# Final combine of routed and shared expert outputs: block sums and block ends redistributed across the Vector, GpSimd, Tensor, Scalar and Sync engines

A Trainium2 kernel in raw Bass, reviewed for correctness before it was run.

## The reference

~~~python
import numpy as np
import jax
import jax.numpy as jnp
def _softmax(x, axis=-1):
    return jax.nn.softmax(x, axis=axis)
def _gelu(x):
    return jax.nn.gelu(x, approximate=True)
def _silu(x):
    return jax.nn.silu(x)
def _sigmoid(x):
    return jax.nn.sigmoid(x)
def _layernorm(x, axis=-1, eps=1e-05):
    m = jnp.mean(x, axis=axis, keepdims=True)
    v = jnp.var(x, axis=axis, keepdims=True)
    return (x - m) / jnp.sqrt(v + eps)
def _scatter_add(tgt, idx, src, axis=0):
    return tgt.at[idx].add(src)
def _segment_sum(src, seg, n):
    return jax.ops.segment_sum(src, seg, n)
kernel_name = 'mk_adaln_d1_jaxref_r8_71baa8'
def setup_inputs(seed: int=0):
    np.random.seed(seed)
    _w = jnp.asarray
    def _L0_attn_setup():
        import jax, jax.numpy as jnp
        import numpy as np
        HIDDEN = 256
        KEY = 256
        EPS = 1e-05
        key = jax.random.key(seed)
        k1, k2, k3 = jax.random.split(key, 3)
        B, S = (4, 256)
        x = jax.random.normal(k1, (B, S, HIDDEN), dtype=jnp.float32)
        bq = 1.0 / np.sqrt(HIDDEN)
        qkv = jax.random.uniform(k2, (HIDDEN, KEY * 3), minval=-bq, maxval=bq, dtype=jnp.float32)
        bo = 1.0 / np.sqrt(KEY)
        o_proj = jax.random.uniform(k3, (KEY, HIDDEN), minval=-bo, maxval=bo, dtype=jnp.float32)
        gamma = jnp.ones((HIDDEN,), dtype=jnp.float32)
        beta = jnp.zeros((HIDDEN,), dtype=jnp.float32)
        return {'x': x, 'qkv': qkv, 'o_proj': o_proj, 'gamma': gamma, 'beta': beta}
    _L0_attn_in = _L0_attn_setup()
    def _L0_ffn_setup():
        import jax, jax.numpy as jnp
        import numpy as np
        TOP_K = 4
        key = jax.random.key(seed)
        ks = jax.random.split(key, 8)
        B, S, D, E, H, HS = (2, 256, 256, 16, 128, 512)
        scaled = lambda k, shape, fan: jax.random.normal(k, shape, jnp.float32) * fan ** (-0.5)
        return {'x': jax.random.normal(ks[0], (B, S, D), jnp.float32), 'w_router': scaled(ks[1], (D, E), D), 'we1': scaled(ks[2], (E, D, H), D), 'we3': scaled(ks[3], (E, D, H), D), 'we2': scaled(ks[4], (E, H, D), H), 'ws1': scaled(ks[5], (D, HS), D), 'ws3': scaled(ks[6], (D, HS), D), 'ws2': scaled(ks[7], (HS, D), HS)}
    _L0_ffn_in = _L0_ffn_setup()
    _L0_c = _w((lambda *s: np.random.randn(*s).astype(np.float32) * 0.05)(2, 256))
    _L0_wmod = _w((lambda *s: np.random.randn(*s).astype(np.float32) * 0.05)(256, 6 * 256) * 256 ** (-0.5))
    _d = {'L0_attn_x': _L0_attn_in['x'], 'L0_attn_qkv': _L0_attn_in['qkv'], 'L0_attn_o_proj': _L0_attn_in['o_proj'], 'L0_attn_gamma': _L0_attn_in['gamma'], 'L0_attn_beta': _L0_attn_in['beta'], 'L0_ffn_w_router': _L0_ffn_in['w_router'], 'L0_ffn_we1': _L0_ffn_in['we1'], 'L0_ffn_we3': _L0_ffn_in['we3'], 'L0_ffn_we2': _L0_ffn_in['we2'], 'L0_ffn_ws1': _L0_ffn_in['ws1'], 'L0_ffn_ws3': _L0_ffn_in['ws3'], 'L0_ffn_ws2': _L0_ffn_in['ws2'], 'L0_c': _L0_c, 'L0_wmod': _L0_wmod}
    _x0 = _d['L0_attn_x']
    _d['L0_attn_x'] = jax.random.normal(jax.random.fold_in(jax.random.key(seed), 1), (2, 1024, 256), dtype=_x0.dtype)
    del _x0
    return _d
def reference(L0_attn_x, L0_attn_qkv, L0_attn_o_proj, L0_attn_gamma, L0_attn_beta, L0_ffn_w_router, L0_ffn_we1, L0_ffn_we3, L0_ffn_we2, L0_ffn_ws1, L0_ffn_ws3, L0_ffn_ws2, L0_c, L0_wmod):
    def _L0_attn_ref(x, qkv, o_proj, gamma, beta):
        import jax, jax.numpy as jnp
        import numpy as np
        HIDDEN = 256
        KEY = 256
        EPS = 1e-05
        residual = x
        mu = jnp.mean(x, axis=-1, keepdims=True)
        var = jnp.mean((x - mu) ** 2, axis=-1, keepdims=True)
        x_norm = (x - mu) / jnp.sqrt(var + EPS) * gamma + beta
        q = x_norm @ qkv[:, :KEY]
        k = x_norm @ qkv[:, KEY:2 * KEY]
        v = x_norm @ qkv[:, 2 * KEY:]
        scale = 1.0 / jnp.sqrt(jnp.float32(KEY))
        scores = jnp.einsum('bsk,btk->bst', q, k) * scale
        S_len = x.shape[1]
        causal = jnp.tril(jnp.ones((S_len, S_len), dtype=bool))
        scores = jnp.where(causal[None], scores, -jnp.inf)
        attn = jax.nn.softmax(scores, axis=-1)
        out = attn @ v
        out = out @ o_proj
        return out + residual
    def _L0_ffn_ref(x, w_router, we1, we3, we2, ws1, ws3, ws2):
        import jax, jax.numpy as jnp
        import numpy as np
        TOP_K = 4
        B, S, D = x.shape
        T = B * S
        E = w_router.shape[1]
        xt = x.reshape(T, D)
        probs = jax.nn.softmax(xt @ w_router, axis=-1)
        top_w, top_i = jax.lax.top_k(probs, TOP_K)
        top_w = top_w / jnp.sum(top_w, axis=-1, keepdims=True)
        cw = jnp.zeros((T, E), xt.dtype).at[jnp.arange(T)[:, None], top_i].add(top_w)
        g = jax.nn.silu(jnp.einsum('td,edh->teh', xt, we1)) * jnp.einsum('td,edh->teh', xt, we3)
        g = g * cw[:, :, None]
        moe_out = jnp.einsum('teh,ehd->td', g, we2)
        shared = jax.nn.silu(xt @ ws1) * (xt @ ws3) @ ws2
        k = TOP_K
        out = shared / (k + 1) + moe_out * (k / (k + 1))
        return out.reshape(B, S, D)
    x = L0_attn_x
    mod = (_silu(L0_c) @ L0_wmod).reshape(L0_c.shape[0], 6, 1, -1)
    sa, ca, ga, sb, cb, gb = (mod[:, 0], mod[:, 1], mod[:, 2], mod[:, 3], mod[:, 4], mod[:, 5])
    ga = (2 * (ga >= 0) - 1) * jnp.maximum(jnp.abs(ga), 0.25)
    gb = (2 * (gb >= 0) - 1) * jnp.maximum(jnp.abs(gb), 0.25)
    h = _layernorm(x, axis=-1) * (1 + ca) + sa
    x = x + ga * _L0_attn_ref(h, L0_attn_qkv, L0_attn_o_proj, L0_attn_gamma, L0_attn_beta)
    h = _layernorm(x, axis=-1) * (1 + cb) + sb
    x = x + gb * _L0_ffn_ref(h, L0_ffn_w_router, L0_ffn_we1, L0_ffn_we3, L0_ffn_we2, L0_ffn_ws1, L0_ffn_ws3, L0_ffn_ws2)
    return x
_drawn_inputs = setup_inputs
def setup_inputs(seed=0):
    import zlib
    import numpy as np
    out = dict(_drawn_inputs(seed))
    spreads = {'L0_attn_gamma': (1.0, 0.6), 'L0_attn_beta': (0.0, 0.8)}
    factors = {'L0_attn_qkv': 5.127,
     'L0_attn_o_proj': 5.288,
     'L0_ffn_w_router': 3.585,
     'L0_ffn_we1': 3.366,
     'L0_ffn_we3': 3.273,
     'L0_ffn_we2': 3.227,
     'L0_ffn_ws1': 7.321,
     'L0_ffn_ws3': 6.899,
     'L0_ffn_ws2': 6.845}
    for name, (base, spread) in spreads.items():
        noise = np.random.default_rng([zlib.crc32(name.encode()), seed]).standard_normal(out[name].shape)
        drawn = base * np.exp(spread * noise) if base else spread * noise
        out[name] = jnp.asarray(drawn.astype(out[name].dtype))
    for name, factor in factors.items():
        out[name] = (out[name] * factor).astype(out[name].dtype)
    return out
~~~

## The kernel before

This version passed the check below.

Parts that the change does not touch are left out, as marked.

~~~python
from contextlib import ExitStack
import concourse.bass as bass
from concourse import mybir
F32 = mybir.dt.float32
F32R = mybir.dt.float32r
I32 = mybir.dt.int32
U32 = mybir.dt.uint32
ALU = mybir.AluOpType
ACT = mybir.ActivationFunctionType
AX = mybir.AxisListType
PE_ENGINE, SP_ENGINE, DVE_ENGINE = mybir.EngineType.PE, mybir.EngineType.SP, mybir.EngineType.DVE
P = 128
D = 256
DC = D // P
B, S = 2, 1024
T = B * S
NT = S // P
TILES = B * NT
E = 16
TOPK = 4
H = 128
HS = 512
SH = HS // H
EX = SH + E
TB = 512
NB = T // TB
BT = TB // P
EPS = 1e-5
BANK = 512
MASKED = -1e30
GATE_FLOOR = 0.25
WX = 3 * D
# ... lines 33 to 37 left out
FIRST = -5
LAST = TILES
KEY_SLOTS = NT + 2
ROW = D + 2 * E
CAP = T
XG_ROWS = E * CAP + P
NTL = (T * TOPK - E) // P + E + 1
NPAIR = NTL // 2
UNITS_SH = NB * SH
RING = 4
Y_ROWS = T * (TOPK + 1) + 2 * RING * P
LOADS = ((0, 4), (7, 12), (4, 7), (12, 16))
LOAD_OF = {e: n for n, (first, end) in enumerate(LOADS) for e in range(first, end)}
def tiles_of(n):
    return range(1 if n == NPAIR - 1 else 2)
def loads_of(n):
    return sum(len(tiles_of(m)) for m in range(n % RING, n + 1, RING))
def products(n):
    return sum(1 + len(tiles_of(m)) for m in range(n + 1))
OWN = 6
RINGED = NPAIR - OWN
def own_loads():
    return sum(len(tiles_of(n)) for n in range(RINGED, NPAIR))
OWN_BEHIND = {5 + 3 * m: RINGED + m for m in range(OWN)}
def kept(n):
    return sum(len(tiles_of(m)) for m in range(n + 1))
TAIL = 3
def slot_of(t):
    return t if t < KEY_SLOTS else t - KEY_SLOTS
def key_runs(first, end):
    runs = []
    for t in range(first, end):
        if runs and slot_of(t) == runs[-1][1] + runs[-1][2]:
            runs[-1][2] += 1
        else:
            runs.append([t - first, slot_of(t), 1])
    return runs
def units_of(t):
    row, i = divmod(t, NT)
    first = row * UNITS + (i if i < BT else BT + 2 * (i - BT))
    return [(first + n // BT, n, min(BT, i + 1 - n)) for n in range(0, i + 1, BT)]
UNITS = BT + 2 * (NT - BT)
PT_RING = 3
def tile_of_unit(u):
    row, v = divmod(u, UNITS)
    return row * NT + (v if v < BT else BT + (v - BT) // 2)
NG = TILES // BT
SENDS = {9: 4, 10: 4, 11: 4, 12: 4, 13: 4, 14: 4, 15: 4, 16: 4}
RANKED_AT = (7, 11, 15)
RESIDUAL_BY_VECTOR = 12
def norms_of(s):
    if s < 0:
        ahead = [[(n, t)] for n, t in ((1, s + 5), (2, s + 4)) if t >= 0]
        return ahead[::-1] if s == -3 else ahead
    later = ((1, s + 4), (2, s + 3)) if s > 0 else ()
    group = [(n, t) for n, t in (*later, (3, s - 2)) if 0 <= t < TILES]
    return [group] if group else []
POWERS = {}
for _group in (g for s in range(FIRST, LAST + 2) for g in norms_of(s)):
# ... lines 97 to 101 left out
UNITS_FIRST = 12
QUERY_FIRST = {1: 3, 2: 3, 3: 1}
def adaln_block(nc, x, qkv, o_proj, gamma, beta, w_router, we1, we3, we2, ws1, ws3, ws2, c_in, wmod, out):
    xg = nc.dram_tensor("xg_rows", (XG_ROWS, ROW), F32, kind="Internal").ap()
    yb = nc.dram_tensor("y_rows", (Y_ROWS, D), F32, kind="Internal").ap()
    ctx = ExitStack()
    with ctx:
        def sem(name):
            return ctx.enter_context(nc.semaphore(name))
        ORIGIN = (nc.sbuf_base + 31) // 32 * 32
        A, Bq, C, X1, HR = 0, 15360, 32768, 40960, 45056
        MISC = 49664
# ... lines 114 to 138 left out
        SCR = A + 13824
# ... lines 140 to 182 left out
        MARKS = free[0]
# ... lines 184 to 234 left out
        KS = KEY_SLOTS * P
        V_HI, Q_HI, V_LO, Q_LO = 0, KEY_SLOTS * D, KEY_SLOTS * D + 2 * D, 2 * KEY_SLOTS * D + 2 * D
# ... lines 237 to 256 left out
        ps = ctx.enter_context(nc.psum_tensor("ps", [P, 8, BANK], F32))
# ... lines 258 to 264 left out
        LG_AT, RANK_AT, COUNT_AT = D, D + 4 * E, D + 8 * E
# ... lines 266 to 284 left out
        s_wqk_hi, s_wqk_lo, s_wvo_hi, s_wvo_lo = (sem(n) for n in ("wqk_hi", "wqk_lo", "wvo_hi", "wvo_lo"))
        tl = {n: sem("t_" + n) for n in (
            "bn1", "stat1", "u", "h", "bn2", "stat2", "xlo", "negmax", "vqlo", "ptlo", "rinv", "x1", "bn3", "stat3",
            "hlo",
            "shift2", "shift3", "rmul", "resid", "z2", "h2row", "lg",
            "xT", "vq", "scores", "pT", "h2T", "pv",
            "xn", "xf", "xhi", "exp", "vqhi", "pthi", "h2f", "hhi")}
        s_veps, s_rstd = sem("variance_eps"), sem("inverse_std")
        s_q, s_qhi, s_qlo = (sem(n) for n in ("query_mm", "query_hi", "query_lo"))
        def inverted(eng, n, t):
            eng.wait_ge(s_rstd, POWERS[n, t])
        def done(eng, stage_, t):
            if t >= 0:
                eng.wait_ge(tl[stage_], t + 1)
        s_rt, s_shifted, s_rexp, s_lg_mm, s_rank_read = (sem(n) for n in (
            "router_chain", "shifted", "router_exp", "last_logits_mm", "rank_read"))
        s_chosen, s_carry, s_rank_mm, s_slots, s_tv, s_places_mm, s_places = (sem(n) for n in (
            "chosen", "carry", "rank_mm", "slots", "tile_values", "places_mm", "places"))
        s_empty, s_regions, s_ones2 = sem("empty_row"), sem("empty_regions"), sem("router_const")
        s_sent = sem("rows_sent")
        s_whi_s, s_wlo_s, s_whi_r, s_wlo_r = (sem(n) for n in (
            "w_hi_shared", "w_lo_shared", "w_hi_routed", "w_lo_routed"))
        s_ab, s_y, s_silu, s_g, s_gated, s_shared = (sem(n) for n in (
            "gate_up_mm", "down_mm", "silu", "g", "shared_gated", "shared_added"))
        s_xs = [sem(f"xs_loaded{n}") for n in range(RING)]
        s_own, s_kept = sem("own_places_loaded"), sem("ends_kept")
        s_back = [sem(f"y_sent{n}") for n in range(RING)]
        s_rxT, s_rxhi, s_rxlo, s_rgu, s_rsilu, s_rg, s_rgT, s_rghi, s_rglo, s_rdown, s_ry = (sem("r_" + n) for n in (
            "xT", "xhi", "xlo", "gate_up", "silu", "g", "gT", "ghi", "glo", "down", "y"))
        s_yin = [[sem(f"y_in{k}_{b}") for b in range(NB)] for k in (1, 2, 3)]
        s_mark_const, s_marks = sem("mark_const"), sem("marks")
        s_sum, s_scaled, s_done = sem("sums"), sem("rows_scaled"), sem("tiles_done")
        x_t = x.rearrange("b (i p) d -> b i p d", p=P)
        out_t = out.rearrange("b (i p) d -> (b i) p d", p=P)
        def load_routed(eng, first, end, sem_):
            for c in range(DC):
                rows = slice(c * P, (c + 1) * P)
                for w, to in ((we1, w1_at(c)), (we3, w3_at(c))):
                    eng.dma_start(w_raw_r[:, first:end, to:to + H],
                                  w[first:end, rows, :].rearrange("e p h -> p e h")).then_inc(sem_, 16)
            eng.dma_start(w_raw_r[:, first:end, W2:WX], we2[first:end].rearrange("e p d -> p e d")).then_inc(sem_, 16)
        def rows_of(n):
            if n < RINGED:
                return [xs[:, n % RING, i, :] for i in tiles_of(n)]
            return [xs_own[2 * (n - RINGED) + i][:] for i in tiles_of(n)]
        def rows_loaded(eng, n):
            if n < RINGED:
                eng.wait_ge(s_xs[n % RING], 16 * loads_of(n))
            else:
                eng.wait_ge(s_own, 16 * own_loads())
        def whole(b):
            return [m[:, b * BT:(b + 1) * BT, :] for m in y_in]
        block = ctx.enter_context(nc.Block())
        @block.sync
        def _(sp):
# ... lines 340 to 381 left out
            done(sp, "xlo", TILES - 1)
            sp.wait_ge(s_gb, 1)
            for n, (first, end) in enumerate(LOADS):
                if n == 2:
# ... lines 386 to 399 left out
            for n in range(RINGED):
# ... lines 401 to 406 left out
                load_rows(n, place[2 * (n % 8):2 * (n % 8) + 2], s_xs[n % RING])
                if n in OWN_BEHIND:
                    m = OWN_BEHIND[n]
                    sp.load(own_place, places[0:1, 2 * m:2 * m + 2])
                    if m == RINGED:
                        sp.wait_ge(s_y, UNITS_FIRST)
                        sp.wait_ge(s_shared, UNITS_FIRST // SH)
                    load_rows(m, own_place, s_own)
            for k in range(TOPK):
                for r in range(RING):
                    sp.wait_ge(s_back[r], counts[k][r])
                for b in (3, 0, 1, 2):
                    first = (1 + k) * T + b * TB
                    sp.dma_start(whole(b)[k], yb[first:first + TB, :].rearrange("(p t) d -> p t d", t=BT)
                                 ).then_inc(s_yin[max(k, 1) - 1][b], 16)
            for b in range(NB - 1):
                sp.wait_ge(s_done, b + 1)
                for t in range(b * BT, (b + 1) * BT):
                    sp.dma_start(out_t[t], x1[:, t, :]).then_inc(s_out, 16)
            for i in range(2):
                sp.wait_ge(s_done, NB + i)
                for t in range((2 * NB - 2 + i) * BT // 2, (2 * NB - 1 + i) * BT // 2):
                    sp.dma_start(out_t[t], x1[:, t, :]).then_inc(s_out, 16)
            for r in range(RING):
                sp.wait_ge(s_back[r], 16 * loads_of(NPAIR - RING + r))
            sp.wait_ge(s_out, 16 * TILES)
        @block.gpsimd
        def _(pool):
            nc.gpsimd.memset(eps[:], EPS).then_inc(s_eps, 1)
            nc.gpsimd.memset(ident[:], 1.0).then_inc(s_const, 1)
            nc.gpsimd.memset(mask_raw[:], 0.0).then_inc(s_const, 1)
            nc.gpsimd.memset(minus_half[:], -0.5).then_inc(s_const, 1)
            pool.wait_ge(s_const, 3)
            pool.wait_ge(s_eps, 1)
            nc.gpsimd.affine_select(out=ident[:], in_=ident[:], compare_op=ALU.is_equal, fill=0.0, base=0,
                                    pattern=[[-1, P]], channel_multiplier=1).then_inc(s_const, 1)
            nc.gpsimd.affine_select(out=mask_raw[:], in_=mask_raw[:], compare_op=ALU.is_ge, fill=MASKED,
                                    base=0, pattern=[[-1, P]], channel_multiplier=1).then_inc(s_const, 1)
            nc.gpsimd.memset(empty[:], 0.0).then_inc(s_empty, 1)
            def router_constants():
                nc.gpsimd.memset(ones[:], 1.0).then_inc(s_ones2, 1)
                nc.gpsimd.memset(earlier[:], 1.0).then_inc(s_ones2, 1)
                nc.gpsimd.memset(carry[:], 0.0).then_inc(s_ones2, 1)
                nc.gpsimd.memset(reset_e[:], 1.0).then_inc(s_ones2, 1)
                pool.wait_ge(s_ones2, 4)
                nc.gpsimd.memset(reset_e[:, :, 0:1], 0.0).then_inc(s_ones2, 1)
                nc.gpsimd.affine_select(out=earlier[:], in_=earlier[:], compare_op=ALU.is_ge, fill=0.0, base=-1,
                                        pattern=[[1, P]], channel_multiplier=-1).then_inc(s_ones2, 1)
                nc.gpsimd.iota(tok_at[:].rearrange("p (b t) -> p b t", t=BT), pattern=[[TB, NB], [1, BT]], base=0,
                               channel_multiplier=BT,
                               allow_small_or_imprecise_dtypes=True).then_inc(s_ones2, 1)
                nc.gpsimd.iota(region[:], pattern=[[CAP, E]], base=0, channel_multiplier=0,
                               allow_small_or_imprecise_dtypes=True).then_inc(s_ones2, 1)
                nc.gpsimd.iota(steps[:], pattern=[[P, E]], base=0, channel_multiplier=0,
                               allow_small_or_imprecise_dtypes=True).then_inc(s_ones2, 1)
                nc.gpsimd.iota(spare[:], pattern=[[0, NTL // (2 * RING)], [P, 2 * RING]], base=T * (TOPK + 1),
                               channel_multiplier=1, allow_small_or_imprecise_dtypes=True).then_inc(s_ones2, 1)
                nc.gpsimd.iota(lane[:], pattern=[[0, 1]], base=0, channel_multiplier=1,
                               allow_small_or_imprecise_dtypes=True).then_inc(s_ones2, 1)
            READ_BY = {1: "h", 2: "xn", 3: "z2"}
            def inverse_std(group):
# ... lines 468 to 472 left out
                wide = (P, len(group))
                nc.gpsimd.tensor_tensor(v, mv[:, norms, j, 1], eps[:].broadcast_to(wide), ALU.add).then_inc(s_veps, 1)
                pool.wait_ge(s_veps, count)
                for n, t in group:
                    done(pool, READ_BY[n], t - 4)
                nc.gpsimd.tensor_tensor(r, v, minus_half[:].broadcast_to(wide), ALU.pow).then_inc(s_rstd, 1)
            def mean_shift(n, t):
                j = place_of(n, t)
# ... lines 481 to 484 left out
            def residual(t):
                done(pool, "h", t)
                if t % NT == 0:
                    pool.wait_ge(s_ga, t // NT + 1)
                nc.gpsimd.tensor_tensor(x1[:, t, :], h[:, t % 2, :], mod_a[:, t // NT, 2 * D:3 * D], ALU.mult
                                        ).then_inc(tl["rmul"], 1)
# ... lines 491 to 493 left out
            sent = [0]
            def send(count):
                for n in range(sent[0], sent[0] + count):
                    t, k = divmod(n, TOPK)
                    if n == 0:
                        pool.wait_ge(s_regions, 16 * 5)
                    if k == 0:
                        done(pool, "h2row", t)
                        pool.wait_ge(s_slots, t // BT + 1)
                    nc.gpsimd.indirect_dma_start(
                        out=xg, out_offset=bass.IndirectOffsetOnAxis(ap=slot_u[:, t, k:k + 1].bitcast(U32), axis=0),
                        in_=hrow[:, t, :], in_offset=None).then_inc(s_sent, 16)
                sent[0] += count
            for s in range(FIRST, LAST + 2):
                if -3 < s < 0:
                    residual(s + 3)
                for m, group in enumerate(norms_of(s)):
                    if s == -3 and m == 1:
                        residual(0)
                    inverse_std(group)
                    for n, t in reversed(group):
                        if n > 1:
                            mean_shift(n, t)
                if 0 <= s and s + 3 < RESIDUAL_BY_VECTOR:
                    residual(s + 3)
                if s == 3:
                    router_constants()
                send(SENDS.get(s, 0))
            done(pool, "scores", TILES - 1)
            nc.gpsimd.iota(first_of[:, 0, :].rearrange("p (r n) -> p r n", r=RING),
                           pattern=[[2, RING], [2 * RING, NPAIR // RING]], base=0, channel_multiplier=0,
                           allow_small_or_imprecise_dtypes=True).then_inc(s_mark_const, 1)
            for r in range(RING):
                nc.gpsimd.memset(sent_all[:, :, r:r + 1], 16.0 * loads_of(NPAIR - RING + r)).then_inc(s_mark_const, 1)
            send(TILES * TOPK - sent[0])
            for n in range(NPAIR):
                r = n % RING
                pool.wait_ge(s_ry, n + 1)
                for i in tiles_of(n):
                    nc.gpsimd.indirect_dma_start(
                        out=yb, out_offset=bass.IndirectOffsetOnAxis(ap=dest[:, 2 * n + i:2 * n + i + 1].bitcast(U32), axis=0),
                        in_=y_sb[:, r, i, :], in_offset=None).then_inc(s_back[r], 16)
        @block.scalar
        def _(act):
            def load_modulation(n):
                act.dma_start(wmod_sb[:, :, 2 * n * D:2 * (n + 1) * D],
                              wmod[:, 2 * n * D:2 * (n + 1) * D].rearrange("(c p) n -> p c n", p=P)
                              ).then_inc(s_ld_wmod[n], 16)
            tables = [0]
            def load_table(func):
                act.wait_ge(s_eps, 1)
                if tables[0]:
                    act.wait_ge(s_table, tables[0])
                nc.scalar.activation(table_out[:], eps[:], func).then_inc(s_table, 1)
                tables[0] += 1
            load_modulation(0)
            load_table(ACT.Silu)
            act.wait_ge(s_ld_c, 16)
# ... lines 552 to 565 left out
            nc.scalar.activation(wqk_hi, ps[:, 6, :].rearrange("p (c d) -> p c d", c=DC), ACT.Copy,
                                 scale=D ** -0.5).then_inc(s_wqk_hi, 1)
            def wvo_copy():
                act.wait_ge(s_wvo_mm, 1)
# ... lines 570 to 589 left out
            def silu_step(n):
# ... lines 591 to 596 left out
                if n == UNITS_FIRST + 1:
                    act.wait_ge(s_shared, UNITS_FIRST // SH)
                nc.scalar.activation(whole, ps[:, bank, :], ACT.Silu).then_inc(s_silu, 1)
            def router_exp(g):
                act.wait_ge(s_shifted, g + 1)
# ... lines 602 to 756 left out
            silu_step(UNITS_FIRST)
            x_hi(0)
            for n in range(NPAIR + 2):
                if n < NPAIR:
                    silu_rows(n)
                if n == 0:
                    x_hi(1)
                if n + 2 < NPAIR:
                    x_hi(n + 2)
                if 0 <= n - 1 < NPAIR:
                    g_rows_hi(n - 1)
                if 0 <= n - 2:
                    y_rows(n - 2)
            for n in range(UNITS_FIRST + 1, UNITS_SH):
                silu_step(n)
        @block.vector
        def _(dve):
            nc.vector.memset(silu_b[:], 1.0).then_inc(s_ones, 1)
            dve.wait_ge(s_ones, 1)
            dve.wait_ge(s_siluc, 1)
            for b in range(B):
                for c in range(DC):
                    nc.vector.tensor_scalar(silu_b[:, b, c, :], silu_b[:, b, c, :], silu_c[:, b, c:c + 1], None,
                                            ALU.mult).then_inc(s_silub, 1)
            def wT_copy():
                dve.wait_ge(s_wt_mm, 2)
                nc.vector.tensor_copy(wT_sb[:, 1, :, :], ps[:, 7, :].rearrange("p (k c) -> p k c", k=DC)
                                      ).then_inc(s_wt_d, 1)
            def modulation1(b):
                dve.wait_ge(s_mod1_mm, b + 1)
                nc.vector.tensor_copy(mod_a[:, b, 0:D], ps[:, b, 0:D]).then_inc(s_mod1, 1)
# ... lines 788 to 790 left out
            def gate(dst, src, tmp):
# ... lines 792 to 795 left out
                if src is not dst:
                    then(nc.vector.tensor_scalar(dst, src, -1.0, GATE_FLOOR, ALU.mult, ALU.max))
                    dve.wait_ge(s_gt, gates[0])
                    then(nc.vector.scalar_tensor_tensor(out=dst, in0=src, scalar=GATE_FLOOR, in1=dst, op0=ALU.max,
                                                        op1=ALU.max))
                else:
                    dve.wait_ge(s_gt, gates[0])
                    then(nc.vector.scalar_tensor_tensor(out=dst, in0=dst, scalar=-1.0, in1=dst, op0=ALU.mult,
# ... lines 804 to 841 left out
            def gate_b_chain():
                dve.wait_ge(s_gb_raw, 1)
                dve.wait_ge(s_ga, 2)
                gate(gate_b[:], gate_b[:], gate_tmp[:]).then_inc(s_gb, 1)
            def stats(n, src, t):
                done(dve, f"stat{n}", t - 4)
# ... lines 848 to 1032 left out
            def split_routed(e):
                dve.wait_ge(s_whi_r, e + 1)
                nc.vector.tensor_tensor(w_lo_r[:, e, :], w_raw_r[:, e, :], w_hi_r[:, e, :].bitcast(F32),
                                        ALU.subtract).then_inc(s_wlo_r, 1)
            def g_step(n):
                bank, whole = unit(n)
                dve.wait_ge(s_silu, n + 1)
                nc.vector.scalar_tensor_tensor(out=whole, in0=whole, scalar=1.0 / (TOPK + 1), in1=ps[:, bank + 1, :],
                                               op0=ALU.mult, op1=ALU.mult).then_inc(s_g, 1)
            def shared_out(b):
                dve.wait_ge(s_y, SH * (b + 1))
                gate_ = gate_b[:, b * TB // S:b * TB // S + 1, :].broadcast_to((P, BT // 2, D))
                if b == 0:
                    dve.wait_ge(s_gb, 1)
                else:
                    dve.wait_ge(s_shared, b)
                for i in range(2):
                    nc.vector.tensor_tensor(gated[:, i * BT // 2:(i + 1) * BT // 2, :],
                                            ps[:, 4 + i, :].rearrange("p (t d) -> p t d", d=D), gate_, ALU.mult
                                            ).then_inc(s_gated, 1)
                dve.wait_ge(s_gated, 2 * (b + 1))
                mine = x1[:, b * BT:(b + 1) * BT, :]
                done(dve, "z2", b * BT + BT - 1)
                nc.vector.tensor_tensor(mine, mine, gated[:], ALU.add).then_inc(s_shared, 1)
            sums = [0]
            def then(ins):
                sums[0] += 1
                ins.then_inc(s_sum, 1)
            def summed():
                dve.wait_ge(s_sum, sums[0])
            def add_place(b, k):
                y = whole(b)
                dve.wait_ge(s_yin[k - 1][b], 32 if k == 1 else 16)
                if k > 1:
                    summed()
                then(nc.vector.tensor_tensor(y[0], y[0], y[k], ALU.add))
            def gate_of(b, n):
                return gate_b[:, b * TB // S:b * TB // S + 1, :].broadcast_to((P, n, D))
            def scale(b):
                y = whole(b)[0]
                summed()
                nc.vector.tensor_tensor(y, y, gate_of(b, BT), ALU.mult).then_inc(s_scaled, 1)
            def finish(b):
                mine = x1[:, b * BT:(b + 1) * BT, :]
                dve.wait_ge(s_shared, b + 1)
                dve.wait_ge(s_scaled, b + 1)
                nc.vector.tensor_tensor(mine, mine, whole(b)[0], ALU.add).then_inc(s_done, 1)
            def last_shared(i):
                dve.wait_ge(s_y, UNITS_SH - 1 + 2 * i)
                nc.vector.tensor_tensor(gated[:, (1 - i) * BT // 2:(2 - i) * BT // 2, :],
                                        ps[:, 4 + i, :].rearrange("p (t d) -> p t d", d=D), gate_of(NB - 1, BT // 2),
                                        ALU.mult).then_inc(s_gated, 1)
            def last_rows(i):
                j = 2 * NB - 2 + i
                mine = x1[:, j * BT // 2:(j + 1) * BT // 2, :]
                dve.wait_ge(s_gated, 2 * (NB - 1) + i + 1)
                nc.vector.tensor_tensor(mine, mine, gated[:, (1 - i) * BT // 2:(2 - i) * BT // 2, :], ALU.add
                                        ).then_inc(s_done, 1)
            def residual_scaled(t):
                done(dve, "resid", t - 1)
                nc.vector.tensor_tensor(x1[:, t, :], h[:, t % 2, :], mod_a[:, t // NT, 2 * D:3 * D], ALU.mult
                                        ).then_inc(tl["rmul"], 1)
            def residual_added(t):
                done(dve, "rmul", t)
                nc.vector.tensor_tensor(x1[:, t, :], x1[:, t, :], x_in[:, t % 4, :], ALU.add
                                        ).then_inc(tl["resid"], 1)
            def stats1(a):
# ... lines 1100 to 1155 left out
            for s in range(0, LAST + 1):
# ... lines 1157 to 1164 left out
                if 0 <= t < TILES:
                    done(dve, "scores", t)
                    done(dve, "exp", t - 4)
                    nc.vector.tensor_reduce(negmax[:, t % 4:t % 4 + 1], score_banks(t), AX.X, ALU.max,
                                            negate=True).then_inc(tl["negmax"], 1)
                if s == LAST:
                    g_step(0)
# ... lines 1172 to 1193 left out
                if 0 <= t < TILES:
# ... lines 1195 to 1201 left out
                    nc.vector.scalar_tensor_tensor(out=x1[:, t, :], in0=pv_out(t),
                                                   scalar=rinv[:, t % 4:t % 4 + 1], in1=x1[:, t, :],
                                                   op0=ALU.mult, op1=ALU.add).then_inc(tl["x1"], 1)
                if RESIDUAL_BY_VECTOR <= c < TILES:
                    residual_scaled(c)
# ... lines 1207 to 1261 left out
            COLUMNS = 16
# ... lines 1263 to 1285 left out
            def g_rows(n):
# ... lines 1287 to 1289 left out
                nc.vector.tensor_tensor(dest[:, of], ends[:, n, 0:len(tiles_of(n)), 0].bitcast(I32),
                                        aside[:, 0, of], ALU.max).then_inc(s_rg, 1)
                for i in tiles_of(n):
                    nc.vector.scalar_tensor_tensor(out=r_g[:, n % 2, i, :], in0=r_silu[:, n % 2, i, :],
                                                   scalar=ends[:, n, i, 1:2],
                                                   in1=ps[:, n % 2, i * D + H:(i + 1) * D], op0=ALU.mult,
                                                   op1=ALU.mult).then_inc(s_rg, 1)
            g_step(UNITS_FIRST)
            x_lo_rows(0)
            shared_out(UNITS_FIRST // SH - 1)
            for n in range(NPAIR + 1):
                if n < NPAIR:
                    g_rows(n)
                if n == 0:
                    x_lo_rows(1)
                if n + 2 < NPAIR:
                    x_lo_rows(n + 2)
                if 0 <= n - 1:
                    g_rows_lo(n - 1)
            add_place(0, 1)
            add_place(1, 1)
            add_place(2, 1)
            add_place(0, 2)
            g_step(UNITS_FIRST + 1)
            add_place(1, 2)
            add_place(2, 2)
            add_place(0, 3)
            scale(0)
            finish(0)
            add_place(1, 3)
            g_step(UNITS_FIRST + 2)
            scale(1)
            finish(1)
            add_place(2, 3)
            g_step(UNITS_FIRST + 3)
            scale(2)
            finish(2)
            last_shared(0)
            last_rows(0)
            last_shared(1)
            last_rows(1)
        @block.tensor
        def _(pe):
            def split3(dst, w, x_, first, last):
                nc.tensor.matmul(dst, w[0], x_[0], start=first, stop=False)
                nc.tensor.matmul(dst, w[0], x_[1], start=False, stop=False)
                return nc.tensor.matmul(dst, w[1], x_[0], start=False, stop=last)
            def modulation(dst, n0, n1, b):
                for c in range(DC):
                    last = nc.tensor.matmul(dst, silu_b[:, b, c, :], wmod_sb[:, c, n0:n1], start=(c == 0),
                                            stop=(c == DC - 1))
                return last
            def turning():
                pe.wait_ge(s_const, 4)
                for _ in range(9):
                    nc.tensor.matmul(ps[:, X0, 0:P], ident[:], ident[:], start=True, stop=True)
            turning()
            pe.wait_ge(s_silub, 2)
# ... lines 1348 to 1378 left out
            def modulation2():
# ... lines 1380 to 1387 left out
                last.then_inc(s_cols_mm, 1)
            def gate_b(b):
                modulation(ps[:, 5, b * D:(b + 1) * D], 5 * D, 6 * D, b).then_inc(s_gb_mm, 1)
            def transpose_back(t):
# ... lines 1392 to 1412 left out
            def rank(g, to):
# ... lines 1414 to 1423 left out
                nc.tensor.matmul(by_tile, ones[:], carry[:, g % 2:g % 2 + 1, :].broadcast_to((P, BT, E)),
                                 start=False, stop=True).then_inc(s_rank_mm, 1)
            def tile_places():
                pe.wait_ge(s_carry, NG)
                nc.tensor.matmul(ps[:, Y1, COUNT_AT:COUNT_AT + E], ones[:], carry[:, NG % 2, :], start=True, stop=True)
            def tile_values():
                pe.wait_ge(s_tv, 1)
                for n, what in enumerate((5, 7, 6, 8, 2)):
                    last = nc.tensor.matmul(ps[:, Y0, n * NTL:(n + 1) * NTL], tv[:, what:what + 1].broadcast_to((P, P)),
                                            ident[:, 0:NTL], start=True, stop=True)
                last.then_inc(s_places_mm, 1)
            def gate_up(n):
                b, e = divmod(n, SH)
                pe.wait_ge(s_wlo_s, min(e, n) + 1)
                if n >= 2:
# ... lines 1439 to 1442 left out
                for bank, to in ((first, w1_at), (first + 1, w3_at)):
                    if n == 0 and to is w3_at:
                        done(pe, "x1", TILES - 2)
                    for c in range(DC):
                        cols_ = slice(to(c), to(c) + H)
                        last = split3(ps[:, bank, :], (w_hi_s[:, e, cols_], w_lo_s[:, e, cols_]),
                                      (h2T_hi[:, b, c, :], h2T_lo[:, b, c, :]), c == 0, c == DC - 1)
                last.then_inc(s_ab, 1)
            def down(n, tiles=range(BT)):
                b, e = divmod(n, SH)
                pe.wait_ge(s_g, n + 1)
                for j in tiles:
                    if e == 0 and 0 < b < NB - 1 and j % 2 == 0:
                        pe.wait_ge(s_gated, 2 * (b - 1) + j // 2 + 1)
                    to = ps[:, 4 + j // 2, j % 2 * D:(j % 2 + 1) * D]
                    tok = slice(j * P, (j + 1) * P)
                    last = nc.tensor.matmul(to, unit(n)[1][:, tok], w_raw_s[:, e, W2:WX],
                                            start=(e == 0 and b < NB - 1 and j % 2 == 0), stop=(e == SH - 1),
                                            skip_group_check=True)
                if BT - 1 in tiles or n == UNITS_SH - 1:
                    last.then_inc(s_y, 1)
            def place_sum(k, first):
                pe.wait_ge(s_yin[max(k, 1) - 1][NB - 1], 32 if k < 2 else 16)
                for j in range(BT):
                    nc.tensor.matmul(ps[:, 4 + j // 2, j % 2 * D:(j % 2 + 1) * D], ident[:],
                                     y_in[k][:, (NB - 1) * BT + j, :], start=(first and j % 2 == 0), stop=False,
                                     skip_group_check=True)
            for s in range(FIRST, LAST + 1):
                if s == -1:
                    modulation1()
                    gate_a()
                if s == 0:
                    gate_b(0)
                    gate_b(1)
                t = s - 1
                if 0 <= t < TILES:
                    if t == 0:
                        pe.wait_ge(s_cols, 1)
                    if t == 1:
                        pe.wait_ge(s_gb_raw, 1)
                    done(pe, "exp", t)
# ... lines 1484 to 1490 left out
                if 0 <= t < TILES:
                    if t in QUERY_FIRST:
                        pe.wait_ge(s_qlo, t)
                    else:
                        done(pe, "vqlo", t)
                    done(pe, "exp", t - 2)
# ... lines 1497 to 1619 left out
            HELD = 24
# ... lines 1621 to 1657 left out
            def rows_down(n, of):
                pe.wait_ge(s_rglo, n + 1)
                if n >= 2:
                    pe.wait_ge(s_ry, n - 2 + 1)
                else:
                    pe.wait_ge(s_gated, 2 * (UNITS_FIRST // SH))
                for i in tiles_of(n):
                    last = split3(ps[:, 4 + n % 2, i * D:(i + 1) * D], (gT_hi[:, n % 2, i, :], gT_lo[:, n % 2, i, :]),
                                  (row(w_hi_r, of[i], W2, WX), row(w_lo_r, of[i], W2, WX)), True, True)
                last.then_inc(s_rdown, 1)
            pe.wait_ge(s_places, 3)
# ... lines 1669 to 1675 left out
            for n in range(NPAIR + 2):
                done_pairs = n - 2
                if done_pairs > 0 and done_pairs % 8 == 0 and HELD + done_pairs <= NPAIR:
                    load_experts(HELD + done_pairs - 8, HELD + done_pairs, done_pairs - 8)
                if n < NPAIR:
                    of[n] = experts_of(n)
                    rows_gate_up(n, of[n])
                if n + 2 < NPAIR:
                    rows_back(n + 2)
                if 0 <= n - 1 < NPAIR:
                    g_back(n - 1)
                if 0 <= n - 2:
                    rows_down(n - 2, of[n - 2])
            gate_up(UNITS_FIRST + 1)
            pe.wait_ge(s_ry, NPAIR)
            place_sum(0, True)
            place_sum(1, False)
            place_sum(2, False)
            down(UNITS_FIRST)
            gate_up(UNITS_FIRST + 2)
            down(UNITS_FIRST + 1)
            gate_up(UNITS_FIRST + 3)
            place_sum(3, False)
            for half in (range(0, BT // 2), range(BT // 2, BT)):
                down(UNITS_FIRST + 2, half)
                down(UNITS_FIRST + 3, half)
_INS = ['L0_attn_x', 'L0_attn_qkv', 'L0_attn_o_proj', 'L0_attn_gamma', 'L0_attn_beta', 'L0_ffn_w_router',
        'L0_ffn_we1', 'L0_ffn_we3', 'L0_ffn_we2', 'L0_ffn_ws1', 'L0_ffn_ws3', 'L0_ffn_ws2', 'L0_c', 'L0_wmod']
_OUTS = [((B, S, D), 'float32')]
def kernel(**inputs):
    import numpy as _np
    import concourse.bacc as _bacc
    from concourse import mybir as _mybir
    from concourse.bass_utils import run_bass_kernel_spmd as _run
    nc = _bacc.Bacc("TRN2", target_bir_lowering=False, num_devices=1)
    arrays, args = {}, []
    for name in _INS:
        a = _np.ascontiguousarray(inputs[name])
        arrays[f"in_{name}_dram"] = a
        args.append(nc.dram_tensor(f"in_{name}_dram", a.shape, _mybir.dt.from_np(a.dtype), kind="ExternalInput").ap())
    for i, (shape, dtype) in enumerate(_OUTS):
        dt = _mybir.dt.from_np(_np.dtype(dtype))
        args.append(nc.dram_tensor(f"out_{i}_dram", shape, dt, kind="ExternalOutput").ap())
# ... lines 1719 to 1722 left out
~~~

## The change

The change shortens the kernel's tail by spreading the last sums over more engines. For the last block, the Vector engine now adds the first three places in SBUF, so the Tensor engine adds only that sum and the fourth place into PSUM, after the shared products that no longer have to wait for them. GpSimd, idle once its scatters are issued, finishes block 0 and adds block 1 into the residual. The last output tile is stored from the Scalar queue beside the Sync queue's store of the tile before it.

~~~diff
--- before.py
+++ after.py
@@ -61,8 +61,9 @@
 OWN_BEHIND = {5 + 3 * m: RINGED + m for m in range(OWN)}
 def kept(n):
     return sum(len(tiles_of(m)) for m in range(n + 1))
 TAIL = 3
+SUMS = ((0, 1), (1, 1), (0, 2), (1, 2), (2, 1), (NB - 1, 1), (NB - 1, 2), (2, 2), (1, 3), (2, 3))
 def slot_of(t):
     return t if t < KEY_SLOTS else t - KEY_SLOTS
 def key_runs(first, end):
     runs = []
@@ -312,9 +313,11 @@
         s_rxT, s_rxhi, s_rxlo, s_rgu, s_rsilu, s_rg, s_rgT, s_rghi, s_rglo, s_rdown, s_ry = (sem("r_" + n) for n in (
             "xT", "xhi", "xlo", "gate_up", "silu", "g", "gT", "ghi", "glo", "down", "y"))
         s_yin = [[sem(f"y_in{k}_{b}") for b in range(NB)] for k in (1, 2, 3)]
         s_mark_const, s_marks = sem("mark_const"), sem("marks")
-        s_sum, s_scaled, s_done = sem("sums"), sem("rows_scaled"), sem("tiles_done")
+        s_sum, s_scaled, s_done, s_ended = sem("sums"), sem("rows_scaled"), sem("tiles_done"), sem("ended_by_pool")
+        def summed_by(b, k):
+            return SUMS.index((b, k)) + 1
         x_t = x.rearrange("b (i p) d -> b i p d", p=P)
         out_t = out.rearrange("b (i p) d -> (b i) p d", p=P)
         def load_routed(eng, first, end, sem_):
             for c in range(DC):
@@ -418,15 +421,15 @@
                 for b in (3, 0, 1, 2):
                     first = (1 + k) * T + b * TB
                     sp.dma_start(whole(b)[k], yb[first:first + TB, :].rearrange("(p t) d -> p t d", t=BT)
                                  ).then_inc(s_yin[max(k, 1) - 1][b], 16)
-            for b in range(NB - 1):
-                sp.wait_ge(s_done, b + 1)
+            for b, ended, count in ((0, s_ended, 3), (2, s_done, 1), (1, s_ended, 4)):
+                sp.wait_ge(ended, count)
                 for t in range(b * BT, (b + 1) * BT):
                     sp.dma_start(out_t[t], x1[:, t, :]).then_inc(s_out, 16)
             for i in range(2):
-                sp.wait_ge(s_done, NB + i)
-                for t in range((2 * NB - 2 + i) * BT // 2, (2 * NB - 1 + i) * BT // 2):
+                sp.wait_ge(s_done, 2 + i)
+                for t in range((2 * NB - 2 + i) * BT // 2, (2 * NB - 1 + i) * BT // 2 - i):
                     sp.dma_start(out_t[t], x1[:, t, :]).then_inc(s_out, 16)
             for r in range(RING):
                 sp.wait_ge(s_back[r], 16 * loads_of(NPAIR - RING + r))
             sp.wait_ge(s_out, 16 * TILES)
@@ -532,8 +535,24 @@
                 for i in tiles_of(n):
                     nc.gpsimd.indirect_dma_start(
                         out=yb, out_offset=bass.IndirectOffsetOnAxis(ap=dest[:, 2 * n + i:2 * n + i + 1].bitcast(U32), axis=0),
                         in_=y_sb[:, r, i, :], in_offset=None).then_inc(s_back[r], 16)
+            def tokens(b):
+                return x1[:, b * BT:(b + 1) * BT, :]
+            first = whole(0)
+            pool.wait_ge(s_sum, summed_by(0, 2))
+            pool.wait_ge(s_yin[2][0], 16)
+            nc.gpsimd.tensor_tensor(first[0], first[0], first[3], ALU.add).then_inc(s_ended, 1)
+            pool.wait_ge(s_gb, 1)
+            pool.wait_ge(s_ended, 1)
+            nc.gpsimd.tensor_tensor(first[0], first[0], gate_b[:, 0:1, :].broadcast_to((P, BT, D)), ALU.mult
+                                    ).then_inc(s_ended, 1)
+            pool.wait_ge(s_shared, 1)
+            pool.wait_ge(s_ended, 2)
+            nc.gpsimd.tensor_tensor(tokens(0), tokens(0), first[0], ALU.add).then_inc(s_ended, 1)
+            pool.wait_ge(s_shared, 2)
+            pool.wait_ge(s_scaled, 1)
+            nc.gpsimd.tensor_tensor(tokens(1), tokens(1), whole(1)[0], ALU.add).then_inc(s_ended, 1)
         @block.scalar
         def _(act):
             def load_modulation(n):
                 act.dma_start(wmod_sb[:, :, 2 * n * D:2 * (n + 1) * D],
@@ -768,8 +787,10 @@
                 if 0 <= n - 2:
                     y_rows(n - 2)
             for n in range(UNITS_FIRST + 1, UNITS_SH):
                 silu_step(n)
+            act.wait_ge(s_done, 3)
+            act.dma_start(out_t[TILES - 1], x1[:, TILES - 1, :]).then_inc(s_out, 16)
         @block.vector
         def _(dve):
             nc.vector.memset(silu_b[:], 1.0).then_inc(s_ones, 1)
             dve.wait_ge(s_ones, 1)
@@ -1074,9 +1095,9 @@
                 nc.vector.tensor_tensor(y, y, gate_of(b, BT), ALU.mult).then_inc(s_scaled, 1)
             def finish(b):
                 mine = x1[:, b * BT:(b + 1) * BT, :]
                 dve.wait_ge(s_shared, b + 1)
-                dve.wait_ge(s_scaled, b + 1)
+                dve.wait_ge(s_scaled, b)
                 nc.vector.tensor_tensor(mine, mine, whole(b)[0], ALU.add).then_inc(s_done, 1)
             def last_shared(i):
                 dve.wait_ge(s_y, UNITS_SH - 1 + 2 * i)
                 nc.vector.tensor_tensor(gated[:, (1 - i) * BT // 2:(2 - i) * BT // 2, :],
@@ -1307,22 +1328,20 @@
                 if 0 <= n - 1:
                     g_rows_lo(n - 1)
             add_place(0, 1)
             add_place(1, 1)
-            add_place(2, 1)
             add_place(0, 2)
             g_step(UNITS_FIRST + 1)
             add_place(1, 2)
+            add_place(2, 1)
+            add_place(NB - 1, 1)
+            g_step(UNITS_FIRST + 2)
+            add_place(NB - 1, 2)
             add_place(2, 2)
-            add_place(0, 3)
-            scale(0)
-            finish(0)
             add_place(1, 3)
-            g_step(UNITS_FIRST + 2)
+            g_step(UNITS_FIRST + 3)
             scale(1)
-            finish(1)
             add_place(2, 3)
-            g_step(UNITS_FIRST + 3)
             scale(2)
             finish(2)
             last_shared(0)
             last_rows(0)
@@ -1456,17 +1475,20 @@
                         pe.wait_ge(s_gated, 2 * (b - 1) + j // 2 + 1)
                     to = ps[:, 4 + j // 2, j % 2 * D:(j % 2 + 1) * D]
                     tok = slice(j * P, (j + 1) * P)
                     last = nc.tensor.matmul(to, unit(n)[1][:, tok], w_raw_s[:, e, W2:WX],
-                                            start=(e == 0 and b < NB - 1 and j % 2 == 0), stop=(e == SH - 1),
+                                            start=(e == 0 and j % 2 == 0), stop=(e == SH - 1),
                                             skip_group_check=True)
                 if BT - 1 in tiles or n == UNITS_SH - 1:
                     last.then_inc(s_y, 1)
-            def place_sum(k, first):
-                pe.wait_ge(s_yin[max(k, 1) - 1][NB - 1], 32 if k < 2 else 16)
+            def place_sum(k):
+                if k == 0:
+                    pe.wait_ge(s_sum, summed_by(NB - 1, 2))
+                else:
+                    pe.wait_ge(s_yin[k - 1][NB - 1], 16)
                 for j in range(BT):
                     nc.tensor.matmul(ps[:, 4 + j // 2, j % 2 * D:(j % 2 + 1) * D], ident[:],
-                                     y_in[k][:, (NB - 1) * BT + j, :], start=(first and j % 2 == 0), stop=False,
+                                     y_in[k][:, (NB - 1) * BT + j, :], start=False, stop=False,
                                      skip_group_check=True)
             for s in range(FIRST, LAST + 1):
                 if s == -1:
                     modulation1()
@@ -1687,16 +1709,14 @@
                 if 0 <= n - 2:
                     rows_down(n - 2, of[n - 2])
             gate_up(UNITS_FIRST + 1)
             pe.wait_ge(s_ry, NPAIR)
-            place_sum(0, True)
-            place_sum(1, False)
-            place_sum(2, False)
             down(UNITS_FIRST)
             gate_up(UNITS_FIRST + 2)
             down(UNITS_FIRST + 1)
             gate_up(UNITS_FIRST + 3)
-            place_sum(3, False)
+            place_sum(0)
+            place_sum(3)
             for half in (range(0, BT // 2), range(BT // 2, BT)):
                 down(UNITS_FIRST + 2, half)
                 down(UNITS_FIRST + 3, half)
 _INS = ['L0_attn_x', 'L0_attn_qkv', 'L0_attn_o_proj', 'L0_attn_gamma', 'L0_attn_beta', 'L0_ffn_w_router',
~~~

## The check

The check is the build for the chip, then a run in the instruction-level simulator with its race detector on. The run must end, and the outputs must be finite and agree with the reference within bounds. The ways it can end:

A. it passes
B. a data race: two accesses to the same memory (SBUF, PSUM or DRAM) that nothing orders, a PSUM bank conflict among them
C. a semaphore race: a wait that different increments can meet, or an increment or clear that is not ordered with a wait and can change what the wait sees
D. deadlock or hang: instructions wait on each other for ever, whether the build finds the cycle, the simulator stops, or the run times out
E. NaN or inf turns up in an output or on the way
F. wrong values: finite, but they differ from the reference by more than the check allows
G. a read of memory that was never written or still holds another tile's data, or an access out of bounds
H. the build refuses the kernel: no space, an operand or instruction that the hardware rules do not allow, or a check of the builder such as low-precision accumulation
I. the chip stops the program with an error

## The review, before the run

**Sum counter.** `summed_by` turns a position in `SUMS` into a count of `s_sum`, so the Vector order must match the tuple. The calls run (0,1), (1,1), (0,2), (1,2), (2,1), (3,1), (3,2), (2,2), (1,3), (2,3), which is `SUMS` exactly.
- GpSimd waits for 3, which is (0,2). The Tensor engine waits for 7, which is (3,2).
- Every `add_place` with k > 1 first calls `summed()`, so the three-place sum is chained.
- The one assumption is that no omitted Vector line calls this `then`. The router, gate and mark chains have their own semaphores (`s_rt`, `s_gt`, `s_marks`). This place deserves the least trust.

**PSUM banks 4 and 5.** The opener was `place_sum(0, True)`; it is now `down(UNITS_FIRST)`.
- Unit 12 has e = 0, and `start=(e == 0 and j % 2 == 0)` now holds for b = 3. At j = 0 and j = 2 it clears a whole bank. At j = 1 and j = 3 the bits are clear, so those matmuls overwrite. This is the zero-region rule of the Trainium skill's "PSUM — Partial Sum Buffer".
- `down(13)`, `place_sum(0)`, `place_sum(3)`, `down(14)` and `down(15)` then accumulate without a start.
- The previous users are finished: `pe.wait_ge(s_ry, NPAIR)` still stands before the opener, and `rows_down` had already waited for six `s_gated`.
- The Vector engine reads bank 4 at `s_y` 15, while the second halves write only bank 5.

**`s_y`.** Units 0 to 13 give 14. The first half of unit 15 gives 15, the second half of unit 14 gives 16, and the second half of unit 15 gives 17. `last_shared` waits for 15 and 17. Both `place_sum` calls precede the 15th increment in PE order.

**Deadlock.** `place_sum(0)` needs `add_place(3, 2)`, which follows `g_step(14)`. That step needs `gate_up(14)`, which the Tensor engine issues earlier.
- `down(13)` needs `g_step(13)`, which waits on `gate_up(13)` and on row loads.
- `g_step(15)` needs `gate_up(15)`, also before `place_sum(0)`.
- The relative order of `down(12)`, `gate_up(14)`, `down(13)` and `gate_up(15)` is kept, so reuse of unit buffers is ordered as before.
- GpSimd waits for `s_scaled` only after all its scatters are issued, so the place loads cannot starve.

**GpSimd on block 0.** `first[0]` is ordered by `s_sum` 3 and `first[3]` by `s_yin[2][0]` at 16. Each dependent Pool instruction waits on the previous one through `s_ended` 1 and 2, as the Trainium skill's "GPSIMD Engine Reference" requires between cores. No operand is in PSUM. Gate row 0 is right for block 0. The `x1` rows are ordered after `shared_out(0)` by `s_shared` 1.

**GpSimd on block 1.** `scale(1)` follows (1,3) and gives `s_scaled` 1. `s_shared` 2 covers `shared_out(1)`. The Vector engine touches neither buffer afterwards.

**Block 2.** `scale(2)` gives `s_scaled` 2, and `finish(2)` waits for `b` = 2. `s_shared` reaches 3 before the pair loop.

**Block 3 inputs.** `add_place(3, 1)` waits for 32 on `s_yin[0][3]`, two loads of 16. (3,2) and `place_sum(3)` each wait for their own 16. No place is lost or counted twice.

**Stores.** `s_ended` 3 releases block 0, `s_done` 1 block 2, `s_ended` 4 block 1, `s_done` 2 tiles 12 and 13, and `s_done` 3 tile 14. The Scalar queue stores tile 15 after `s_done` 3. That is 12 + 2 + 1 + 1 = 16 stores, so `s_out` reaches 256, and the wait for 256 needs all of them from both queues.

**Names and space.** There is one new semaphore and no new buffer. In the Pool block `gate_b` is still the tensor; the function of that name is local to the Tensor block.

**Numerics.** The additions are fp32 in another order, and the gate still applies once to each routed sum.

**Remaining doubt.** Omitted buffer addresses could alias `y_in` of block 3, which is now read later than before. Nothing visible suggests it.

A 87%, B 5%, C 2%, D 2%, E 0.5%, F 2%, G 0.5%, H 1%, I 0%.

Forecast: A.

## The result

The version passed the check. It also gave the right result on a Trainium2 chip.

## Which parts matter

Each of these was run through the same check:

- the change without its part at lines 536 to 772 (from `@block.scalar`) of the kernel before: deadlocked ("DeadlockException: Deadlock detected! / simulate(): machine quiescent with 5 timeline(s) still parked — deadlock: /   core 0 I-1004: parked on SemWait { wait: SyncWait { sync_type: semaphore, id: 252, ant_name: Some("ended_by_pool"), wait_mode: sem_ge_imm, wait_value: Some(3), wait_reg: None }, receive_overhead_ns: 0 }")
- the change without its part at lines 1464 to 1698 (from `def place_sum(k, first):`) of the kernel before: failed with a data race ("RaceCondition: Single-core race (core 0) / WRITE(y_in0_97) without proper synchronization with prior op READ(y_in0_97) which is PE instruction #2140, but this WRITE is only synchronized with PE instructions through #2139. / Prior Instruction I-9876 :  PE Matmult wait:S[y_in1_3]>=32 out=[dt.float32@ps_set+2048:[[4096, 128], [1, 256]]] in=[dt.float32@y_in0_97_set+3072:[[4096, 128], [1, 256]], dt.float32@ident_103_set:[[128, 128], [1, 128]]] start_tensor_calc=True stop_tensor_calc=False tile_size=(128, 128) tile_position=(0, 0) ")

## Why

**Block 3 sums in SBUF, then PSUM.** The riskiest coupling is `y_in[0]` for block 3. The Vector engine now rewrites it twice, in `add_place(NB - 1, 1)` and `add_place(NB - 1, 2)`, and the Tensor engine then reads it. The order comes from `pe.wait_ge(s_sum, summed_by(NB - 1, 2))`. That pair is seventh in `SUMS` and its call is seventh in Vector order, so the wait is for 7.

The run without the Tensor part shows what this wait buys. There the old `place_sum(0, True)` read the rows on the loads alone. The printed prior instruction fits it: wait `S[y_in1_3]>=32`, input offset 3072 = 12 × 256, which is tile `(NB - 1) * BT + 0`, output offset 2048 = 4 × 512, which is bank 4, and start set. The write to `y_in0_97` was ordered only through the Tensor instruction before that read. The message does not name the writer. The first block-3 add fits, since its load wait is the same 32 and it follows `g_step(UNITS_FIRST + 1)`.

The part left out begins at `def place_sum`, so the new start flag in `down` stayed. There `down(UNITS_FIRST)`, coming after the three old sums, would have cleared the bits of banks 4 and 5 and overwritten those sums, so places 0 to 2 would have been lost. The race came first, so the values are not run. A wait for 6 instead of 7 would leave the second add unordered with the read; not run.

**The new opener of banks 4 and 5.** `down(UNITS_FIRST)` now starts the group with `start=(e == 0 and j % 2 == 0)`. `NTL` is 80 and `NPAIR` is 40, so pair 38 leaves bits set in columns 256 to 511 of bank 4. Pair 39, with one tile, leaves them set in columns 0 to 255 of bank 5.

Had `b < NB - 1` stayed in the condition, j = 1 and j = 2 would have added onto stale rows; not run. As written, j = 0 and j = 2 clear the bits of their whole bank, and j = 1 and j = 3 overwrite. `pe.wait_ge(s_ry, NPAIR)` stands before this opener.

**GpSimd's ends.** The run without the GpSimd and Scalar parts parked on `ended_by_pool` at 3. In code order, the waiter is Sync's first store trip, `(0, s_ended, 3)`, after its place loads. The increments belong after GpSimd's last scatter, and in that run they do not exist. Sync therefore waits for a value nobody raises.

In the full version GpSimd supplies 3 for block 0 and 4 for block 1. Its inputs are ordered by `s_sum` 3, `s_yin[2][0]` 16, `s_gb` 1, `s_shared` 1 and 2, and `s_scaled` 1. None of these depends on Sync's final stores.

**Counts.** `finish(2)` and the two `last_rows` give `s_done` 1, 2 and 3. Sync stores 15 tiles and Scalar stores tile 15, which makes 16 × 16 = 256. Without the Scalar store the total stops at 240, which would also hang; the run above does not show this separately, because its printed wait is the earlier one.

**No cycle.** `place_sum(0)` waits for a Vector add that follows `g_step(14)`. That step needs `gate_up(14)`, which the Tensor engine has already issued.

**Not settled.** No run isolates the start flag, the `s_ended` chain within GpSimd, or `dve.wait_ge(s_scaled, b)`. The pass shows they are sufficient, not that each is needed. No timing is shown, so whether the tail became shorter is open.

## On a chip

This version also gave the right result on a Trainium2 chip, so what stays open is mainly speed. The Trainium skill's "SBUF — State Buffer" says a Vector instruction with two SBUF inputs and a GpSimd instruction that reads SBUF exclude each other, and GpSimd's new adds can now overlap such Vector adds. No measurement of that cost is shown.

## The review in hindsight

The forecast was right. The deciding step was matching the Vector calls against `SUMS` entry by entry, which gave 3 for GpSimd and 7 for the Tensor engine. The race in the run without the Tensor part concerns the read which that 7 orders. The `s_out` and `s_y` counts also hold.

There is one real flaw. The review says the `s_ended` waits between Pool instructions are what the GpSimd page "requires between cores". That rule concerns an instruction reading partitions that a different core wrote. These instructions are elementwise over the same partitions, so each core reads its own 16, and the cited rule does not by itself demand the waits. The waits are sound, and no run shows whether they are needed, but the reason given was too strong.

The review also stated the bank rule without saying what the old opener's absence would have left behind. Counting pairs 38 and 39 shows which columns would have gone wrong.

## What to carry to other kernels

When a sum moves to another engine, change the reader's wait along with it: a wait on the loads no longer orders the read once an engine rewrites the loaded buffer in place, as the race above shows. When stores are released by a new semaphore, check that its increments exist and reach each awaited value. When the first matmul into a PSUM bank changes, move the start flag with it and count which columns the previous group left with their bits set.
